# A change to a kernel

A Trainium2 kernel in raw Bass. Each change is traced through the code before it is run; then its result is given, and at the end why.

## The inputs

The reference program's inputs, by name, type and shape:

~~~text
L0_attn_x: float32 [4, 512, 128]
L0_attn_wq: float32 [128, 128]
L0_attn_wk: float32 [128, 128]
L0_attn_wv: float32 [128, 128]
L0_attn_wo: float32 [128, 128]
L0_ffn_wqkv: float32 [2, 128, 1536]
L0_ffn_q_scale: float32 [2, 64]
L0_ffn_k_scale: float32 [2, 64]
L0_ffn_wo: float32 [2, 512, 128]
L0_ffn_ln_g: float32 [2, 128]
L0_ffn_ln_b: float32 [2, 128]
L0_ffn_w1: float32 [2, 128, 682]
L0_ffn_b1: float32 [2, 682]
L0_ffn_w2: float32 [2, 341, 128]
L0_ffn_b2: float32 [2, 128]
L1_attn_w_qkv: float32 [128, 6144]
L1_attn_w_out: float32 [1024, 128]
L1_ffn_router_w: float32 [128, 8]
L1_ffn_router_b: float32 [8]
L1_ffn_W1: float32 [8, 128, 512]
L1_ffn_b1: float32 [8, 512]
L1_ffn_W2: float32 [8, 512, 128]
L1_ffn_b2: float32 [8, 128]
L2_attn_time_mix_k: float32 [1, 1, 128]
L2_attn_time_mix_v: float32 [1, 1, 128]
L2_attn_time_mix_r: float32 [1, 1, 128]
L2_attn_time_decay: float32 [128]
L2_attn_time_first: float32 [128]
L2_attn_Wk: float32 [128, 128]
L2_attn_Wv: float32 [128, 128]
L2_attn_Wr: float32 [128, 128]
L2_attn_Wo: float32 [128, 128]
L2_ffn_Wr: float32 [8, 128]
L2_ffn_Wqkv: float32 [8, 128, 384]
L2_ffn_Wo: float32 [8, 128, 128]
L3_attn_norm_w: float32 [128]
L3_attn_norm_b: float32 [128]
L3_attn_W_in: float32 [256, 128]
L3_attn_b_in: float32 [256]
L3_attn_A: float32 [256, 16]
L3_attn_B_ssm: float32 [256, 16]
L3_attn_C_ssm: float32 [256, 16]
L3_attn_W_out: float32 [128, 256]
L3_attn_b_out: float32 [128]
L3_ffn_gate_w: float32 [64, 128]
L3_ffn_w_gate: float32 [64, 96, 128]
L3_ffn_w_up: float32 [64, 96, 128]
L3_ffn_w_down: float32 [64, 128, 96]
~~~

## The kernel

This version passes the check below. Parts that the changes do not touch are left out, as marked.

~~~python
from contextlib import ExitStack
import concourse.bass as bass
from concourse import mybir
from concourse.alu_op_type import AluOpType as ALU
ACT = mybir.ActivationFunctionType
AX = mybir.AxisListType.X
F32 = mybir.dt.float32
BF16 = mybir.dt.bfloat16
U32 = mybir.dt.uint32
P = 128
B, S, D = 4, 512, 128
TB = S // P
# ... lines 13 to 1005 left out
        after = core.cf[:, C_AFTER:C_AFTER + P].unsqueeze(1).to_broadcast([P, TB, P])
# ... lines 1007 to 1150 left out
                        for u in range(NU):
                            project(b, h + 2, u + 1)
                            turn_probs(b, h, u)
                        look_scores(b, h + 2)
                        if h == 0:
                            pe.wait_ge(added, b + 1)
                        weigh_values(b, h)
                        if h == TURN_AT:
                            turn(pe, core, ln, b + 1, xn, psP, turned)
                    pe.wait_ge(y_ready, b + 1)
                    for t in range(TB):
                        last = pe.transpose(psO[:, t * P:(t + 1) * P], yT[:, t * P:(t + 1) * P], core.ident)
                    last.then_inc(y_turned, 1)
            @block.vector
            def _(dve):
                def mask_look(b, h):
                    dve.wait_ge(look_tanh, b * H + h + 1)
                    dve.scalar_tensor_tensor(out=look[:, :].rearrange("p (t i) -> p t i", t=TB),
                                             in0=th_look[:, :].rearrange("p (t i) -> p t i", t=TB), scalar=1.0,
                                             in1=after, op0=ALU.add, op1=ALU.mult).then_inc(look_ready, 1)
                def lowering(b, h):
                    dve.wait_ge(sum_tanh, b * H + h + 1)
                    dve.scalar_tensor_tensor(out=lower[:, h % 2, :], in0=th_sum[:, :], scalar=1.0, in1=psD[:, :],
                                             op0=ALU.add, op1=ALU.mult).then_inc(lower_ready, 1)
                ln.vector(dve, 0, lambda t: core.X[:, t, :], lambda t: xn[:, t, :])
                mask_look(0, 0)
                lowering(0, 0)
                mask_look(0, 1)
                dve.wait_ge(xt_ready, 1)
                dve.tensor_copy(xT[:, :], xT_next[:, :]).then_inc(xt_moved, 1)
                dve.memset(inv[:, :], 0.0).then_inc(added, 1)
                dve.wait_ge(added, 1)
                with dve.Fori(0, B) as b:
                    def next_tokens(t):
                        return core.X[:, b * TB + TB + t, :]
                    for h in range(H):
                        c = Chain(dve, vec, b * (H * VEC) + h * VEC)
                        if h == LN_AT:
                            ln.statistics(dve, b + 1, next_tokens)
                        if h == LN_AT + 1:
                            ln.finish(dve, b + 1, next_tokens, lambda t: xn[:, t, :])
                        lowering(b, h + 1)
                        dve.wait_ge(lower_ready, b * H + h + 1)
                        for u in range(NU + 1):
                            if u < NU:
                                dve.wait_ge(scores_done, (b * H + h) * NU + u + 1)
                                for i, at in UNITS[u]:
                                    diag = psS[:, u, at + i * P:at + (i + 1) * P]
                                    c(dve.scalar_tensor_tensor(out=diag, in0=lower[:, h % 2, i * P:(i + 1) * P],
                                                               scalar=-0.5, in1=diag, op0=ALU.mult, op1=ALU.add))
                                c.wait()
                                for i, at in UNITS[u]:
                                    last = dve.tensor_reduce(neg_max[:, i:i + 1], psS[:, u, at:at + (i + 1) * P],
                                                             AX, ALU.max, negate=True)
                                last.then_inc(max_ready, 1)
                            if u >= 1:
                                dve.wait_ge(probs_ready, (b * H + h) * NU + u)
                                for i, at in UNITS[u - 1]:
                                    c(dve.reciprocal(inv[:, i:i + 1], sums[:, i:i + 1]))
                                c.wait()
                                for i, at in UNITS[u - 1]:
                                    row = probs[:, u - 1, at:at + (i + 1) * P]
                                    last = dve.tensor_scalar(row, row, inv[:, i:i + 1], None, ALU.mult)
                                last.then_inc(normed, 1)
                        assert c.n == VEC, c.n
                        mask_look(b, h + 2)
                    dve.tensor_copy(xT[:, :], xT_next[:, :]).then_inc(xt_moved, 1)
                    dve.wait_ge(y_turned, b + 1)
                    add_to_stream(dve, core, b, psO[:, :], added)
                    dve.wait_ge(added, b + 2)
def layer0_ffn(nc, core):
    DEPTH, H, DH, WIN = 2, 8, 64, 64
    HALF = D // 2
    HID = 341
    CH = (HID + P - 1) // P
    last_rows = HID - (CH - 1) * P
    K = WIN + P
    QK_SCALE = 8.0
    NU = TB * 2
    HU = H // 2
# ... lines 1231 to 1237 stand in the diff
        def sem(name):
            return core.semaphore(ctx, "L0f_" + name)
        ln = LayerNorm(nc, ctx, "L0f_ln", core)
        w = core.w["L0f"]
        x = sb("x", [P, TB, D])
        h = sb("h", [P, TB, D])
        hT = sb("hT", [P, S])
        table = sb("table", [P, DEPTH, 2, 2, TB * DH])
        scratch = sb("scratch", [P, 2 * HU * K])
        squares = scratch[:, 0:2 * S].rearrange("p (j n) -> p j n", j=2)
        norms = sb("norms", [P, 2, TB, H])
        root = sb("root", [P, 2, TB, H])
        guess = sb("guess", [P, 2, TB, H])
        corr = sb("corr", [P, 2, TB, H])
        inv_norm = sb("inv_norm", [P, 2, TB, H])
        qk = sb("qk", [P, 2, TB, S])
        part = sb("part", [P, 2, S])
        qkT = sb("qkT", [P, 2, HU, S])
        v = sb("v", [P, TB, S])
        v_before = sb("v_before", [WIN, TB, S])
        neg_max = sb("neg_max", [P, TB, H])
        bias = sb("bias", [P, TB, H])
        sums = sb("sums", [P, TB, H])
        inv = sb("inv", [P, TB, H])
        probs = scratch[:, :].rearrange("p (j g k) -> p j g k", j=2, g=HU)
        own_T = qk[:, 1, 0:2, :]
        before_T = qk[0:WIN, 1, 2:4, :]
        o = part[:, 0, :]
        oT = part[:, 1, :]
        gelu = qk[:, 0, 0:CH, :]
        gated = qk[:, 1, 0:CH, :]
        psS = ctx.enter_context(nc.psum_tensor("L0f_psS", [P, 4, S], F32))
        psP = ctx.enter_context(nc.psum_tensor("L0f_psP", [P, 2, S], F32))
        psO = ctx.enter_context(nc.psum_tensor("L0f_psO", [P, S], F32))
        psX = ctx.enter_context(nc.psum_tensor("L0f_psX", [P, S], F32))
        (tables, shifted, half_ready, h_ready, turned, ht_ready, qk_done, squared, vec, v_done, v_ready, squares_used,
         rotated, before_loaded, norms_ready, rooted, inv_ready, k_scaled, q_late, qk_ready,
         qk_turned, qkt_ready, scores_done, bias_ready, probs_ready, own_turned, before_turned,
         own_ready, before_ready, av_done, o_ready, o_turned, ot_ready, y_done, x_ready, a_done, g_done, gelu_ready,
         gated_ready, out_done, added) = (sem(n) for n in (
             "tables shifted half_ready h_ready turned ht_ready qk_done squared vec v_done v_ready squares_used "
             "rotated before_loaded norms_ready rooted inv_ready k_scaled q_late qk_ready "
             "qk_turned qkt_ready scores_done bias_ready probs_ready own_turned before_turned "
             "own_ready before_ready av_done o_ready o_turned ot_ready y_done x_ready a_done g_done gelu_ready "
             "gated_ready out_done added").split())
        VEC = 2 * 20
        shift_in = core.cf[:, C_SHIFT:C_SHIFT + P]
        shift_over = core.cf[:, C_OVER:C_OVER + P]
        def rows(c):
            return P if c < CH - 1 else last_rows
        def halves(ap):
            return ap.rearrange("p (h a d) -> p h a d", h=H, a=2)
        def first_key(t):
            return WIN if t == 0 else 0
        def scores_of(n):
            return psS[:, 2 * (n % 2):2 * (n % 2) + 2, 0:2 * K].rearrange("p b (g k) -> p b g k", g=2)
        with nc.Block() as block:
            @block.sync
            def _(sp):
                load_layer1_weights(core, sp)
                for bl in range(B * DEPTH):
                    sp.wait_ge(v_ready, bl * TB + TB)
                    sp.dma_start(v_before[:, 1:TB, :], v[WIN:P, 0:TB - 1, :]).then_inc(before_loaded, 16)
                    sp.wait_ge(before_loaded, bl * 16 + 16)
            @block.gpsimd
            def _(pool):
                with pool.Fori(0, B * DEPTH) as bl:
                    def add_swapped(n):
                        j, t = KINDS[n]
                        pool.wait_ge(rotated, bl * NQK + n + 1)
                        pool.tensor_tensor(qk[:, j, t, :], qk[:, j, t, :], part[:, n % 2, :],
                                           ALU.add).then_inc(qk_ready, 1)
                    for n in range(TB):
                        add_swapped(n)
                    for t in range(TB):
                        k = qk[:, 1, t, :].rearrange("p (h d) -> p h d", h=H)
                        pool.wait_ge(qk_ready, bl * NPOOL + t + 1)
                        pool.wait_ge(inv_ready, bl * 2 + 1)
                        pool.tensor_tensor(k, k, inv_norm[:, 1, t, :].unsqueeze(2).to_broadcast([P, H, DH]),
                                           ALU.mult).then_inc(k_scaled, 1)
                        if TB + t < NPOOL:
                            add_swapped(TB + t)
            @block.scalar
            def _(act):
# ... lines 1322 to 1329 left out
                with act.Fori(0, B) as b:
                    ln.scalar(act, b * 3)
                    for l in range(DEPTH):
# ... lines 1333 to 1336 left out
                        for n in range(NQK):
                            act.wait_ge(qk_done, bl * NQK + n + 1)
                            if 2 <= n < TB + 2:
                                act.wait_ge(squares_used, bl * TB + n - 1)
                            if n >= TB + 2:
                                act.wait_ge(squared, bl * NQK + n - 1)
# ... lines 1343 to 1355 left out
                        for m in range(NQK):
                            if m == NQK // 2:
                                roots(bl, 0)
                            t = m // 2
                            act.wait_ge(qk_turned, bl * NQK + m + 1)
# ... lines 1361 to 1400 left out
            def _(pe):
# ... lines 1402 to 1464 left out
                with pe.Fori(0, B) as b:
                    for l in range(DEPTH):
# ... lines 1467 to 1478 left out
                        for n in range(NQK):
                            j, t = KINDS[n]
                            if n >= 4:
                                pe.wait_ge(rotated, bl * NQK + n - 3)
                                pe.wait_ge(squared, bl * NQK + n - 3)
# ... lines 1484 to 1491 left out
                        for m in range(NQK):
                            t = m // 2
                            if m % 2:
                                if TB + t < NPOOL:
                                    pe.wait_ge(qk_ready, bl * NPOOL + TB + t + 1)
                                else:
                                    pe.wait_ge(q_late, bl * (NQK - NPOOL) + TB + t - NPOOL + 1)
                                if t >= 1:
                                    pe.wait_ge(qkt_ready, bl * NQK + m - 1)
                            else:
                                pe.wait_ge(k_scaled, bl * TB + t + 1)
                                if t >= 2:
                                    pe.wait_ge(qkt_ready, bl * NQK + m - 3)
                            for g in range(HU):
                                ps = psX[:, g * P:(g + 1) * P] if m % 2 else psP[:, t % 2, g * P:(g + 1) * P]
                                last = pe.transpose(ps, qk[:, 1 - m % 2, t, g * P:(g + 1) * P], core.ident)
                            last.then_inc(qk_turned, 1)
                        pe.wait_ge(qkt_ready, bl * 8 + 8)
                        for n in range(NU + 4):
                            if n < NU:
                                scores(bl, n)
                            if 0 <= n - 1 < NU:
                                turn_probs(bl, n - 1)
                            if 0 <= n - 2 < NU:
                                weigh_values(bl, n - 2)
                            if n - 3 >= 0 and (n - 3) % 2 and n - 3 < NU:
                                turn_out(bl, (n - 3) // 2)
                            if n - 4 >= 0 and (n - 4) % 2:
                                project_out(bl, l, (n - 4) // 2)
                        pe.wait_ge(x_ready, bl * (TB + 1) + TB)
                        shift(0, b)
                        for t in range(TB):
                            pe.wait_ge(ln.ready, b * (3 * TB) + (l + 1) * TB + t + 1)
                            last = pe.transpose(psX[:, t * P:(t + 1) * P], h[:, t, :], core.ident)
                        last.then_inc(turned, 1)
                        pe.wait_ge(ht_ready, bl * 2 + 2)
                        for c in range(CH):
                            ps = psS[:, 3, :] if c == 0 else psP[:, c - 1, :]
                            pe.matmul(ps[0:rows(c), :], w["w1"][:, l, HID + c * P:HID + c * P + rows(c)], hT[:, :],
                                      start=True, stop=True).then_inc(g_done, 1)
                            pe.matmul(psS[0:rows(c), c, :], w["w1"][:, l, c * P:c * P + rows(c)], hT[:, :],
                                      start=True, stop=True).then_inc(a_done, 1)
                        pe.wait_ge(gated_ready, bl * CH + CH)
                        for t in range(TB):
                            out = psO[:, t * P:(t + 1) * P]
                            for c in range(CH):
                                pe.matmul(out, gated[0:rows(c), c, t * P:(t + 1) * P], w["w2"][0:rows(c), l, c, :],
                                          start=c == 0, stop=False)
                            last = pe.matmul(out, core.ones_row, w["b2"][0:1, l, :], start=False, stop=True)
                        last.then_inc(out_done, 1)
            @block.vector
            def _(dve):
                core.wait_weights(dve, "L0f")
                for l in range(DEPTH):
                    for j in range(2):
                        for f in range(2):
                            last = dve.tensor_tensor(
                                table[:, l, j, f, :].rearrange("p (t d) -> p t d", t=TB),
                                w["pos"][:, j, f, :].rearrange("p (t d) -> p t d", t=TB),
                                w["scales"][:, l * 4 + j * 2 + f, :].unsqueeze(1).to_broadcast([P, TB, DH]), ALU.mult)
                last.then_inc(tables, 1)
                dve.wait_ge(tables, 1)
                def inverse(c, bl, j):
                    scale = 1.0 if j else QK_SCALE
                    dve.wait_ge(rooted, bl * 2 + (1 - j) + 1)
                    c(dve.reciprocal(guess[:, j, :, :], root[:, j, :, :]))
                    c.wait()
                    c(dve.tensor_tensor(corr[:, j, :, :], guess[:, j, :, :], guess[:, j, :, :], ALU.mult))
                    c.wait()
                    c(dve.tensor_tensor(corr[:, j, :, :], corr[:, j, :, :], norms[:, j, :, :], ALU.mult))
                    c.wait()
                    c(dve.tensor_scalar(corr[:, j, :, :], corr[:, j, :, :], -0.5 * scale, 1.5 * scale,
                                        ALU.mult, ALU.add))
                    c.wait()
                    dve.tensor_tensor(inv_norm[:, j, :, :], corr[:, j, :, :], guess[:, j, :, :],
                                      ALU.mult).then_inc(inv_ready, 1)
                with dve.Fori(0, B) as b:
                    ln.vector(dve, b * 3, lambda t: core.X[:, b * TB + t, :], lambda t: x[:, t, :])
                    c = Chain(dve, vec, b * VEC)
                    for l in range(DEPTH):
                        bl = b * DEPTH + l
                        if l == 0:
                            dve.wait_ge(ln.ready, b * (3 * TB) + TB)
                        dve.tensor_copy(h[:, :, 0:HALF], x[:, :, 0:HALF]).then_inc(h_ready, 1)
                        for n in range(NQK):
                            j, t = KINDS[n]
                            ps = psS[:, n % 4, :]
                            cos = table[:, l, j, 0, t * DH:(t + 1) * DH].unsqueeze(1).to_broadcast([P, H, DH])
                            sin = table[:, l, j, 1, t * DH:(t + 1) * DH].rearrange("p (a d) -> p a d", a=2)
                            dve.wait_ge(squared, bl * NQK + n + 1)
                            if n < TB:
                                dve.tensor_reduce(norms[:, j, t, :],
                                                  squares[:, n % 2, :].rearrange("p (h d) -> p h d", h=H),
                                                  AX, ALU.add).then_inc(squares_used, 1)
                            dve.tensor_tensor(qk[:, j, t, :].rearrange("p (h d) -> p h d", h=H),
                                              ps.rearrange("p (h d) -> p h d", h=H), cos, ALU.mult)
                            if n >= 2:
                                dve.wait_ge(qk_ready, bl * NPOOL + n - 1)
                            for a in range(2):
                                last = dve.tensor_tensor(halves(part[:, n % 2, :])[:, :, a, :],
                                                         halves(ps)[:, :, 1 - a, :],
                                                         sin[:, a, :].unsqueeze(1).to_broadcast([P, H, DH // 2]),
                                                         ALU.mult)
                            last.then_inc(rotated, 1)
                            if n >= NPOOL:
                                dve.wait_ge(rotated, bl * NQK + n + 1)
                                dve.tensor_tensor(qk[:, j, t, :], qk[:, j, t, :], part[:, n % 2, :],
                                                  ALU.add).then_inc(q_late, 1)
                            if t == TB - 1:
                                if n < TB:
                                    dve.wait_ge(squares_used, bl * TB + n + 1)
                                dve.tensor_scalar(norms[:, j, :, :], norms[:, j, :, :], 1e-24, None,
                                                  ALU.max).then_inc(norms_ready, 1)
                            if n == TB:
                                inverse(c, bl, 1)
                        inverse(c, bl, 0)
                        dve.wait_ge(inv_ready, bl * 2 + 2)
                        for n in range(NU + 4):
                            if n < NU:
                                t, half = n // 2, n % 2
                                hs = slice(half * HU, half * HU + HU)
                                dve.wait_ge(scores_done, bl * NU + n + 1)
                                c(dve.tensor_reduce(neg_max[:, t, hs].rearrange("p (g b) -> p b g", b=2),
                                                    scores_of(n)[:, :, :, first_key(t):K], AX, ALU.max, negate=True))
                                c.wait()
                                dve.tensor_tensor(bias[:, t, hs], neg_max[:, t, hs], inv_norm[:, 0, t, hs],
                                                  ALU.mult).then_inc(bias_ready, 1)
                            m = n - 1
                            if 0 <= m < NU:
                                dve.wait_ge(own_turned, bl * NU + m + 1)
                                if m >= 2:
                                    dve.wait_ge(av_done, bl * NU + m - 1)
                                dve.tensor_copy(own_T[:, m % 2, :], psP[:, 0, :]).then_inc(own_ready, 1)
                            m = n - 2
                            if m >= 0 and m % 2 and m < NU:
                                t = m // 2
                                dve.wait_ge(av_done, bl * NU + m + 1)
                                dve.wait_ge(probs_ready, bl * NU + m + 1)
                                if t >= 1:
                                    dve.wait_ge(o_turned, bl * TB + t)
                                c(dve.reciprocal(inv[:, t, :], sums[:, t, :]))
                                c.wait()
                                dve.tensor_tensor(o.rearrange("p (h d) -> p h d", h=H),
                                                  psO[:, :].rearrange("p (h d) -> p h d", h=H),
                                                  inv[:, t, :].unsqueeze(2).to_broadcast([P, H, DH]),
                                                  ALU.mult).then_inc(o_ready, 1)
                            m = n - 4
                            if m >= 0 and m % 2:
                                t = m // 2
                                dve.wait_ge(y_done, bl * TB + t + 1)
                                dve.tensor_tensor(x[:, t, :], x[:, t, :], psX[:, 0:D], ALU.add).then_inc(x_ready, 1)
                        dve.wait_ge(x_ready, bl * (TB + 1) + TB)
                        dve.tensor_copy(h[:, :, 0:HALF], x[:, :, 0:HALF]).then_inc(h_ready, 1)
                        dve.wait_ge(h_ready, bl * 2 + 2)
                        dve.wait_ge(half_ready, bl * 2 + 2)
                        ln.vector(dve, b * 3 + 1 + l, lambda t: h[:, t, :], lambda t: h[:, t, :])
                        for k in range(CH):
                            r = rows(k)
                            dve.wait_ge(gelu_ready, bl * CH + k + 1)
                            dve.wait_ge(a_done, bl * CH + k + 1)
                            dve.scalar_tensor_tensor(out=gated[0:r, k, :], in0=psS[0:r, k, :],
                                                     scalar=w["b1"][0:r, l * 2 * CH + k:l * 2 * CH + k + 1],
                                                     in1=gelu[0:r, k, :], op0=ALU.add,
                                                     op1=ALU.mult).then_inc(gated_ready, 1)
                        dve.wait_ge(out_done, bl + 1)
                        dve.tensor_tensor(x[:, :, :], x[:, :, :], psO[:, :].rearrange("p (t d) -> p t d", t=TB),
                                          ALU.add).then_inc(x_ready, 1)
                        dve.wait_ge(x_ready, bl * (TB + 1) + TB + 1)
                    xb = core.X[:, bass.ds(b * TB, TB), :]
                    dve.tensor_tensor(xb, xb, x[:, :, :], ALU.add).then_inc(added, 1)
                    dve.wait_ge(added, b + 1)
                    assert c.n == VEC, c.n
def layer2_ffn(nc, core):
    E, TOPK = 8, 64
    PAIRS = E // 2
    ROT = 32
    SCALE = float(D) ** -0.5
    G = D + 2 * ROT
    BP = P // B
    TOP = 23
    with ExitStack() as ctx:
# ... lines 1673 to 2473 left out
~~~

## The check

Each version is built for the chip and then run in the instruction-level simulator with its race detector on. The run must end, and the outputs must be finite and agree with the reference within bounds. A version can fail by a data race, a semaphore race, a deadlock, NaN or inf, wrong values, a read of memory that it has not written, or a refusal by the build. The simulator fills memory that was never written with NaN and refuses most reads of bytes that still belong to an earlier tile. The race detector takes semaphore waits and drains, with what follows from them, as order. Queue order serves between TensorE's matmuls and transposes, except in the row-tile case below; on another engine it does not order a compute instruction's write after an earlier compute instruction's read, whatever the distance. It also counts as data races, when nothing orders them, two engines on one PSUM bank and 32-partition quadrant, reads included; two matmuls from different row tiles of one tiling mode into one bank and quadrant; and two Pool instructions in which different Q7 cores both read or both write the same 16 partitions, the cores being counted from each operand's start partition. A wait on an engine's compute instruction covers its earlier compute instructions. Most reads of SBUF or PSUM bytes last written under another tensor's name are refused, padding included.

## Change 1, to the kernel above

~~~diff
--- before.py
+++ after.py
@@ -1231,7 +1231,7 @@
     NB = NU - 2
     KINDS = [(1, t) for t in range(TB)] + [(0, t) for t in range(TB)]
     NQK = len(KINDS)
-    NPOOL = NQK - 2
+    NPOOL = NQK - 3
     with ExitStack() as ctx:
         def sb(name, shape, dt=F32):
             return ctx.enter_context(nc.sbuf_tensor("L0f_" + name, shape, dt))
~~~

### Trace

1. The diff has one hunk, in the setup of `layer0_ffn`. `NPOOL = NQK - 2` becomes `NPOOL = NQK - 3`. With `TB` = 4, `KINDS` has 8 entries, so `NQK` = 8 and `NPOOL` falls from 6 to 5. No shape or buffer size changes. The name is used in Pool's `add_swapped` guard and `qk_ready` wait, in PE's choice between `qk_ready` and `q_late`, and in DVE's `qk_ready` wait and `n >= NPOOL` branch. The buffers touched are `qk` and `part`.

2. Pool's share. `for n in range(TB): add_swapped(n)` does n = 0..3. The second loop has `if TB + t < NPOOL: add_swapped(TB + t)`, which now holds only for t = 0, giving n = 4. Pool therefore adds five tiles per `bl`, each with `.then_inc(qk_ready, 1)`. At the end of `bl` = 0, `qk_ready` is 5, and a stride of `bl * NPOOL` = `bl * 5` agrees. The k waits `bl * NPOOL + t + 1` reach 1..4 and are met by n = 0..3.

3. DVE's share. `if n >= NPOOL` now covers n = 5, 6, 7, giving three `q_late` increments per `bl`. Is the new add at n = 5 ordered? It follows `dve.wait_ge(rotated, bl * NQK + n + 1)`, which is 6 at `bl` = 0 and is the increment on the last write of `part[:, 1, :]`. That wait covers the earlier DVE write of `qk[:, 0, 1, :]` too. Operands are SBUF fp32 of equal shape, as at n = 6. This add is in order.

4. PE's share. For odd m, t = m // 2. At t = 0, 4 < 5 holds, so the wait is `qk_ready` >= 5, met by Pool's n = 4. At t = 1 the `else` gives `q_late` >= `bl * 3 + 4 + 1 - 5 + 1` = 1, at t = 2 it is 2, at t = 3 it is 3. These match n = 5, 6, 7 in order, so the tile split itself is consistent.

5. Is the reuse of `part` safe? DVE guards it with `if n >= 2: dve.wait_ge(qk_ready, bl * NPOOL + n - 1)`. At `bl` = 0:
   n = 2 waits for 1, which is Pool's n = 0;
   n = 3 waits for 2, n = 4 for 3, n = 5 for 4, all from Pool's k adds;
   n = 6 waits for 5, which is Pool's n = 4, the last reader of `part[:, 0, :]`;
   n = 7 waits for 6.
   The previous reader of `part[:, 1, :]` is now DVE's own n = 5 add. The n = 6 wait on `rotated` >= 7 covers that earlier instruction, so the bytes would be ordered; the count is the remaining question.

6. Can `qk_ready` reach 6 while DVE stands at n = 7 of `bl` = 0? Pool has given 5 in this trip. DVE's own add at n = 5 increments `q_late`, not `qk_ready`. With `NPOOL` = 6 the same wait was 6 and Pool's n = 5 supplied it; that supplier is gone.

7. Pool's next increment would come from `add_swapped(0)` of `bl` = 1, behind `pool.wait_ge(rotated, bl * NQK + n + 1)` = 9. DVE has made 7 `rotated` increments (n = 0..6). The eighth sits behind the blocked wait and the ninth needs the following `l`. So DVE waits for Pool and Pool waits for DVE.

8. Does n = 6 get through, so that the block is really at n = 7? Pool's n = 4 follows the k scaling of t = 0, which needs `inv_ready` >= 1. DVE issues `inverse(c, bl, 1)` at the end of n = 4, before n = 5 and 6, so it is available. Parts of ACT are left out, including its `rooted` increments; this chain is unchanged by the edit.

9. The remaining engines do not release it. PE stops at m = 7 at the latest, on `q_late` >= 3, since only n = 5 and n = 6 add. The ACT body is partly left out; the printed count of six Pool increments against stride 6 before the edit leaves no room for another source of `qk_ready`. `c.n` is 2 × (8 + 8 + 4) = 40 and equals `VEC`, so that assertion holds.

10. Weighing: the accesses before the block are ordered by the waits in steps 3 and 5, with no new unwritten read. The impossible wait for `qk_ready` >= 6 at n = 7 of the first trip is certain on every schedule. The forecast is a deadlock between DVE and Pool.

Verdict before the run: it deadlocks (chance of passing: 2 in 100).

### Result

The version deadlocked.

~~~text
DeadlockException: Deadlock detected!
simulate(): machine quiescent with 23 timeline(s) still parked — deadlock:
  core 0 I-4489: parked on SemWait { wait: SyncWait { sync_type: semaphore, id: 146, ant_name: Some("L0f_v_ready"), wait_mode: sem_ge_imm, wait_value: Some(8), wait_reg: None }, receive_overhead_ns: 0 }
  core 0 I-4521: parked on SemWait { wait: SyncWait { sync_type: semaphore, id: 148, ant_name: Some("L0f_rotated"), wait_mode: sem_ge_reg, wait_value: None, wait_reg: Some("Pool_tmp_4518") }, receive_overhead_ns: 35 }
  core 0 I-4695: parked on SemWait { wait: SyncWait { sync_type: semaphore, id: 150, ant_name: Some("L0f_norms_ready"), wait_mode: sem_ge_reg, wait_value: None, wait_reg: Some("Activation_tmp_4692") }, receive_overhead_ns: 8 }
[cut]
~~~

## Trying a fix

Steps 6 and 7 found it: Pool parked on `L0f_rotated` fits their wait for 9; the DVE line is cut. At n = 7 the earlier reader of `part[:, 1, :]` is DVE's n = 5 add, so the reuse wait must count `q_late` once n - 2 reaches `NPOOL`.

~~~diff
--- before.py
+++ after.py
@@ -1587,5 +1587,8 @@
                                               ps.rearrange("p (h d) -> p h d", h=H), cos, ALU.mult)
                             if n >= 2:
-                                dve.wait_ge(qk_ready, bl * NPOOL + n - 1)
+                                if n - 2 < NPOOL:
+                                    dve.wait_ge(qk_ready, bl * NPOOL + n - 1)
+                                else:
+                                    dve.wait_ge(q_late, bl * (NQK - NPOOL) + n - 2 - NPOOL + 1)
                             for a in range(2):
                                 last = dve.tensor_tensor(halves(part[:, n % 2, :])[:, :, a, :],
~~~

At n = 7 the wait becomes `q_late` >= `bl * 3 + 1`, which the n = 5 add supplies before it; n = 2 to 6 keep counts that Pool's five adds meet. Each later `q_late` increment follows a `rotated` wait that covers the earlier add, so the new wait brings no semaphore race. Left-out ACT lines could still hold a use of `NPOOL`, and Pool now scales three k tiles in a row; both are small risks. Chance of passing: 93 in 100.

The patched version passed the check.

The run confirms that the wait at n = 7 was the block and that five Pool adds per trip suffice; the patched version was not run on a chip. The patch cures the fault, keeps `NPOOL = NQK - 3` and adds no order, since the `rotated` wait at n = 6 already covers the n = 5 add. By that order, limiting the guard to `2 <= n < NPOOL + 2` would be another mend, untested.

## Why change 1 failed

A wait ends only if its count can be produced without first passing that same wait. The code's arithmetic shows that the wait at n = 7 breaks this rule. With `NPOOL` = 6, n - 2 was at most 5, so the reuse guard always named an add that Pool made. A chip would hang too; the Trainium skill's page on debugging hangs lists unsatisfiable semaphore waits as a cause.

The trace in hindsight. Step 6 decided it by comparing the five `qk_ready` increments with the 6 awaited at n = 7, and step 7 closed the cycle; both hold.

Step 8 noted that part of ACT is left out, and step 9 relied partly on that unseen body. The patched version, which alters only the wait at n = 7, passes, so nothing there held a second fault that the check meets. The forecast of step 3 that the n = 5 add is free of races is supported by that run, which keeps the add and its order. Step 5's order through the n = 6 wait on `rotated` is not tested alone, since the patch adds a `q_late` wait at n = 7.

To carry over. When a constant moves work from one engine to another, recheck every wait that counted the old engine's increments, including guards for buffer reuse two iterations later, and confirm for every iteration that the awaited count can still be produced without first passing that wait.
